# A change to a kernel

A Trainium2 kernel in raw Bass. Each change is traced through the code before it is run; then its result is given, and at the end why.

## The inputs

The reference program's inputs, by name, type and shape:

~~~text
x: float32 [32, 128, 128]
itok_B_0_2: int32 [32]
itok_B_0_7: int32 [32]
L0_cond_w1_nr: float32 [128, 128]
L0_cond_b1_nr: float32 [128]
L0_cond_w2_nr: float32 [128, 128]
L0_cond_b2_nr: float32 [128]
L0_cond_w1_tsr: float32 [128, 128]
L0_cond_b1_tsr: float32 [128]
L0_cond_w2_tsr: float32 [128, 128]
L0_cond_b2_tsr: float32 [128]
L0_cond_w1_sr: float32 [128, 256]
L0_cond_b1_sr: float32 [256]
L0_cond_w2_sr: float32 [256, 128]
L0_cond_b2_sr: float32 [128]
L0_cond_w3_sr: float32 [128, 128]
L0_cond_b3_sr: float32 [128]
L0_cond_gamma: float32 [128]
L0_cond_beta: float32 [128]
L1_cond_Wi: float32 [8, 128, 512]
L1_cond_bi: float32 [8, 512]
L1_cond_Wo: float32 [8, 512, 128]
L1_cond_bo: float32 [8, 128]
L1_cond_gamma: float32 [8, 128]
L1_cond_beta: float32 [8, 128]
~~~

## The kernel

This version passes the check below.

~~~python
from contextlib import ExitStack
import concourse.bass as bass
from concourse import mybir
P = 128
G = 4
ALU = mybir.AluOpType
ACT = mybir.ActivationFunctionType
F32 = mybir.dt.float32
F32R = mybir.dt.float32r
I32 = mybir.dt.int32
EPS0 = 1e-5
EPS1 = 1e-12
def conditional_then_expert_layers(nc, x, indices, w0, rows0, cols0_dram, wi, wo, b_hid_dram, rows1, out):
    N, S, H = x.shape
    _, E, I = wi.shape
    NG = N // G
    KI = I // P
    BR = 4
    NR, TSR, SR = range(3)
    AHEAD = 3
    assert S == P and H == P and I == 4 * P and NG % 2 == 0 and NG >= 6
    assert w0.shape == (H, 9 * H) and rows0.shape == (5 * H,) and rows1.shape == (3 * E * H,)
    with ExitStack() as ctx:
        def sb(name, shape, dt=F32):
            return ctx.enter_context(nc.sbuf_tensor(name, shape, dt))
        def psum(name, shape):
            return ctx.enter_context(nc.psum_tensor(name, shape, F32))
        def sem(name):
            return ctx.enter_context(nc.semaphore(name))
        ident = sb("ident", [P, P])
        raw_idx = sb("raw_idx", [P, 2, N], I32)
        idx_tmp = sb("idx_tmp", [1, 2, N], I32)
        is_sr = sb("is_sr", [P, N + G], I32)
        sr_mask = sb("sr_mask", [P, G], I32)
        branch = sb("branch", [1, N + 2 * G], I32)
        expert_of = sb("expert_of", [1, N], I32)
        x_in = sb("x_in", [P, 2, G, H])
        tok = sb("tok", [P, N, H])
        n_tok = sb("n_tok", [P, 2, G, H])
        x1T = sb("x1T", [P, G + N, S])
        w_in = sb("w_in", [P, 4, H])
        w_first = sb("w_first", [P, 2, G, H])
        w_last = sb("w_last", [P, BR, H])
        w_mid = sb("w_mid", [P, 2, H])
        gb0_row = sb("gb0_row", [P, 2, H])
        cols0 = sb("cols0", [P, 7])
        SR_HI, MID, GAMMA, BETA = range(3, 7)
        b_last = sb("b_last", [P, BR, H])
        wi_sb = sb("wi_sb", [P, E, I])
        wo_sb = sb("wo_sb", [P, E, KI, H])
        b_hid = sb("b_hid", [P, E, KI])
        w_hid = sb("w_hid", [P, 4, I])
        bo_row = sb("bo_row", [P, E, H])
        g1_row = sb("g1_row", [P, E, H])
        be1_row = sb("be1_row", [P, E, H])
        xT = sb("xT", [P, G, S])
        h_lo = sb("h_lo", [P, 2, G, S])
        h_hi = sb("h_hi", [P, G, S])
        h_sr = sb("h_sr", [P, G, S])
        hidT = sb("hidT", [P, 2, KI, S])
        stats0 = sb("stats0", [P, G, 6])
        mv0 = sb("mv0", [P, 2, G, 2])
        var0 = sb("var0", [P, 2, G])
        rstd0 = sb("rstd0", [P, 2, G])
        stats1 = sb("stats1", [P, 2, 6])
        mv1 = sb("mv1", [P, 2, 2, 2])
        var1 = sb("var1", [P, 2, 2])
        rstd1 = sb("rstd1", [P, 2, 2])
        eps0 = sb("eps0", [P, G])
        eps1 = sb("eps1", [P, 2])
        gelu_fetched = sb("gelu_fetched", [P, 1])
        minus_half = sb("minus_half", [P, G])
        p_xT = psum("p_xT", [P, G, S])
        p_hT = [psum(f"p_hT{k}", [P, G, S]) for k in range(2)]
        p_mid = psum("p_mid", [P, G, S])
        p_last = psum("p_last", [P, G, H])
        p_x1T = psum("p_x1T", [P, G, S])
        p_hid = [psum(f"p_hid{k}", [P, I]) for k in range(2)]
        p_out = (p_mid, p_xT)
        idx_loaded = sem("idx_loaded")
        x_loaded = [sem(f"x_loaded{k}") for k in range(2)]
        tok_start_loaded = sem("tok_start_loaded")
        tok_rest_loaded = sem("tok_rest_loaded")
        w_in_loaded = sem("w_in_loaded")
        cols0_loaded = sem("cols0_loaded")
        b_last_loaded = sem("b_last_loaded")
        b_hid_loaded = sem("b_hid_loaded")
        w0_loaded = sem("w0_loaded")
        wi_loaded = sem("wi_loaded")
        wo_loaded = sem("wo_loaded")
        bo_loaded = sem("bo_loaded")
        rows_loaded = sem("rows_loaded")
        zeroed = sem("zeroed")
        ident_made = sem("ident_made")
        idx_step = sem("idx_step")
        idx_ready = sem("idx_ready")
        psum_cleared = sem("psum_cleared")
        xT_done = sem("xT_done")
        xT_copied = sem("xT_copied")
        w_first_ready = sem("w_first_ready")
        lo_done = sem("lo_done")
        hi_done = sem("hi_done")
        h_ready = sem("h_ready")
        mid_done = sem("mid_done")
        sr_ready = sem("sr_ready")
        mask_ready = sem("mask_ready")
        selected = sem("selected")
        last_done = sem("last_done")
        xb_ready = sem("xb_ready")
        y_ready = sem("y_ready")
        stats0_ready = sem("stats0_ready")
        mv0_ready = sem("mv0_ready")
        var0_ready = sem("var0_ready")
        rstd0_ready = sem("rstd0_ready")
        n_ready = sem("n_ready")
        residual_ready = sem("residual_ready")
        x1T_done = sem("x1T_done")
        x1T_copied = sem("x1T_copied")
        bo_ready = sem("bo_ready")
        biased = sem("biased")
        w_hid_ready = sem("w_hid_ready")
        hid_done = sem("hid_done")
        hidT_ready = sem("hidT_ready")
        o_done = sem("o_done")
        r_ready = sem("r_ready")
        stats1_ready = sem("stats1_ready")
        mv1_ready = sem("mv1_ready")
        var1_ready = sem("var1_ready")
        rstd1_ready = sem("rstd1_ready")
        centred = sem("centred")
        y1_ready = sem("y1_ready")
        stored = sem("stored")
        sp_passed = sem("sp_passed")
        dve_passed = sem("dve_passed")
        x_dram = x.rearrange("(g j) s h -> g s j h", j=G)
        out_dram = out.rearrange("(g j) s h -> g s j h", j=G)
        def wait_alone(eng, s, value, passed):
            eng.wait_ge(s, value)
            eng.sem_inc(passed, 1)
        def group(t, g):
            return t[:, bass.ds(g * G, G), :]
        registers = {}
        def load_values(eng, name, src, first, count, top):
            for k in range(count):
                if f"{name}{k}" not in registers:
                    registers[f"{name}{k}"] = eng.alloc_register(f"{name}{k}")
            regs = [registers[f"{name}{k}"] for k in range(count)]
            eng.load(regs, src[0:1, bass.ds(first, count)])
            return regs, lambda k: eng.snap(regs[k], min_val=0, max_val=top)
        block = ctx.enter_context(nc.Block())
        def row(ap, first, n, parts=P):
            return ap[first:first + n].rearrange("(a n) -> a n", a=1).broadcast_to([parts, n])
        def flat(t):
            return t.rearrange("p a h -> p (a h)")
        W0 = 3 * 16
        ROWS = 2 * 16
        ZEROED = 6
        FIRST, LAST = 3, NG - 2
        @block.sync
        def _(sp):
            def load_x(g, par):
                if g > 1:
                    sp.wait_ge(xT_done, g - 1)
                sp.dma_start(x_in[:, par], x_dram[g]).then_inc(x_loaded[par], 16)
            def token_major(first, count):
                return x[first * G:(first + count) * G].rearrange("n s h -> s n h")
            load_x(0, 0)
            sp.dma_start(flat(w_in[:]), w0[:, 0:4 * H]).then_inc(w_in_loaded, 16)
            load_x(1, 1)
            sp.dma_start(flat(w_mid[:]), w0[:, 7 * H:9 * H]).then_inc(w0_loaded, 16)
            sp.dma_start(flat(b_last[:, 0:3, :]), row(rows0, 0, 3 * H)).then_inc(b_last_loaded, 16)
            sp.dma_start(flat(w_last[:, 0:3, :]), w0[:, 4 * H:7 * H]).then_inc(w0_loaded, 16)
            sp.dma_start(tok[:, 0:2 * G, :], token_major(0, 2)).then_inc(tok_start_loaded, 16)
            sp.dma_start(flat(gb0_row[:]), row(rows0, 3 * H, 2 * H)).then_inc(w0_loaded, 16)
            sp.dma_start(b_hid[:], b_hid_dram).then_inc(b_hid_loaded, 16)
            load_x(2, 0)
            load_x(3, 1)
            sp.dma_start(tok[:, 2 * G:N, :], token_major(2, NG - 2)).then_inc(tok_rest_loaded, 16)
            sp.dma_start(flat(bo_row[:]), row(rows1, 0, E * H)).then_inc(bo_loaded, 16)
            load_x(4, 0)
            load_x(5, 1)
            sp.dma_start(wi_sb[:], wi).then_inc(wi_loaded, 16)
            for g in range(6, NG):
                load_x(g, g % 2)
            sp.dma_start(wo_sb[:], wo).then_inc(wo_loaded, 16)
            for k, t in enumerate((g1_row, be1_row)):
                sp.dma_start(flat(t[:]), row(rows1, (k + 1) * E * H, E * H)).then_inc(rows_loaded, 16)
            with sp.Fori(0, NG - 1) as g:
                wait_alone(sp, y1_ready, g * G + G, sp_passed)
                sp.dma_start(out_dram[bass.ds(g, 1)].rearrange("a s j h -> (a s) j h"),
                             group(tok, g)).then_inc(stored, 16)
            for first in (N - G, N - G + 2):
                sp.wait_ge(y1_ready, first + 2)
                sp.dma_start(out[first:first + 2].rearrange("n s h -> s n h"), tok[:, first:first + 2, :]).then_inc(stored, 16)
            sp.wait_ge(stored, 16 * (NG + 1))
        @block.gpsimd
        def _(pool):
            nc.gpsimd.memset(ident[:], 0.0).then_inc(zeroed, 1)
            pool.wait_ge(zeroed, 1)
            nc.gpsimd.affine_select(out=ident[:], in_=ident[:], compare_op=ALU.not_equal, fill=1.0, base=0,
                                    pattern=[[-1, P]], channel_multiplier=1).then_inc(ident_made, 1)
            nc.gpsimd.memset(b_last[:, 3, :], 0.0).then_inc(zeroed, 1)
            nc.gpsimd.memset(w_last[:, 3, :], 0.0).then_inc(zeroed, 1)
            nc.gpsimd.memset(minus_half[:], -0.5).then_inc(zeroed, 1)
            nc.gpsimd.memset(eps0[:], EPS0).then_inc(zeroed, 1)
            nc.gpsimd.memset(eps1[:], EPS1).then_inc(zeroed, 1)
            nc.gpsimd.memset(n_tok[:, 1], 0.0).then_inc(n_ready, G)
            pool.wait_ge(zeroed, ZEROED)
            def add_last_bias(g):
                _, br = load_values(pool, "pool_br", branch, g * G, G, BR - 1)
                for j in range(G):
                    at = tok[:, bass.ds(g * G + j, 1), :]
                    nc.gpsimd.tensor_tensor(out=at, in0=at, in1=b_last[:, bass.ds(br(j), 1), :], op=ALU.add).then_inc(xb_ready, 1)
            def invert_deviation0(g, par):
                pool.wait_ge(mv0_ready, g * G + G)
                nc.gpsimd.tensor_tensor(out=var0[:, par, :], in0=mv0[:, par, :, 1], in1=eps0[:], op=ALU.add).then_inc(var0_ready, 1)
                pool.wait_ge(var0_ready, g + 1)
                nc.gpsimd.tensor_tensor(out=rstd0[:, par, :], in0=var0[:, par, :], in1=minus_half[:], op=ALU.pow).then_inc(rstd0_ready, 1)
            def residual(g, par):
                pool.wait_ge(n_ready, g * G + 2 * G)
                nc.gpsimd.tensor_tensor(out=group(tok, g), in0=n_tok[:, par],
                                        in1=gb0_row[:, 0:1, :].broadcast_to([P, G, H]), op=ALU.mult).then_inc(residual_ready, 1)
            def add_bo(i, e):
                nc.gpsimd.tensor_tensor(out=tok[:, bass.ds(i, 1), :], in0=tok[:, bass.ds(i, 1), :],
                                        in1=bo_row[:, bass.ds(e, 1), :], op=ALU.add).then_inc(biased, 1)
            def invert_deviation1(u, par):
                if not isinstance(u, int) or u > 1:
                    pool.wait_ge(y1_ready, 2 * u - 2)
                pool.wait_ge(mv1_ready, 2 * u + 2)
                nc.gpsimd.tensor_tensor(out=var1[:, par, :], in0=mv1[:, par, :, 1], in1=eps1[:], op=ALU.add).then_inc(var1_ready, 1)
                pool.wait_ge(var1_ready, u + 1)
                nc.gpsimd.tensor_tensor(out=rstd1[:, par, :], in0=var1[:, par, :], in1=minus_half[:, 0:2], op=ALU.pow).then_inc(rstd1_ready, 1)
            def step(g, par):
                if not isinstance(g, int) or g < NG - 1:
                    add_last_bias(g + 1)
                invert_deviation0(g, par)
                residual(g - 1, 1 - par)
            pool.wait_ge(idx_ready, 1)
            pool.wait_ge(b_last_loaded, 16)
            pool.wait_ge(tok_start_loaded, 16)
            add_last_bias(0)
            add_last_bias(1)
            pool.wait_ge(tok_rest_loaded, 16)
            invert_deviation0(0, 0)
            pool.wait_ge(w0_loaded, W0)
            step(1, 1)
            pool.wait_ge(bo_loaded, 16)
            nc.gpsimd.tensor_tensor(out=bo_row[:], in0=bo_row[:], in1=gb0_row[:, 1:2, :].broadcast_to([P, E, H]),
                                    op=ALU.add).then_inc(bo_ready, 1)
            step(2, 0)
            with pool.Fori(FIRST, LAST, 2) as g:
                step(g, 1)
                step(g + 1, 0)
            pool.wait_ge(residual_ready, 2)
            pool.wait_ge(bo_ready, 1)
            def group_step(q, first=False):
                _, ex = load_values(pool, "pool_ex", expert_of, q * G, G, E - 1)
                for j in range(G):
                    add_bo(q * G + j, ex(j))
                    if j % 2 == 1 and not first:
                        invert_deviation1(2 * q - 4 + j // 2, j // 2)
            group_step(0, True)
            step(NG - 1, 1)
            residual(NG - 1, 1)
            group_step(1, True)
            group_step(2)
            pool.wait_ge(residual_ready, NG)
            with pool.Fori(3, NG) as q:
                group_step(q)
            for u in range(2 * NG - 4, 2 * NG):
                invert_deviation1(u, u % 2)
        @block.tensor
        def _(pe):
            def transpose_x(g, par):
                pe.wait_ge(x_loaded[par], 8 * (g - par) + 16)
                for j in range(G):
                    mm = nc.tensor.transpose(p_xT[:, j, :], x_in[:, par, j, :], ident[:])
                mm.then_inc(xT_done, 1)
            def transpose_n(g, par):
                pe.wait_ge(n_ready, g * G + 2 * G)
                if isinstance(g, int) and g >= NG - 4:
                    pe.wait_ge(x1T_copied, g + 1)
                for j in range(G):
                    mm = nc.tensor.transpose(p_x1T[:, j, :], n_tok[:, par, j, :], ident[:])
                mm.then_inc(x1T_done, 1)
            def load_branches(g, par):
                return load_values(pe, f"pe_br{par}_", branch, g * G, G, BR - 1)
            def first_product(g, par, after_mid=True):
                pe.wait_ge(w_first_ready, g * G + G)
                pe.wait_ge(xT_copied, g + 1)
                for j in range(G):
                    mm = nc.tensor.matmul(p_hT[0][:, j, :], w_first[:, par, j, :], xT[:, j, :], start=True, stop=True)
                    if j == 0 and after_mid:
                        mm.then_inc(mid_done, 1)
                mm.then_inc(lo_done, 1)
                nc.tensor.matmul(flat(p_hT[1][:]), w_in[:, 3, :], flat(xT[:]), start=True, stop=True).then_inc(hi_done, 1)
            def mid_product(g, par, c):
                for j in range(G):
                    with pe.If_eq(c[j], SR):
                        pe.wait_ge(h_ready, (G + 1) * (g + 1))
                        nc.tensor.matmul(p_mid[:, j, :], w_mid[:, 0, :], h_lo[:, par, j, :], start=True, stop=False)
                        nc.tensor.matmul(p_mid[:, j, :], w_mid[:, 1, :], h_hi[:, j, :], start=False, stop=True)
            def last_product(g, par, c):
                pe.wait_ge(selected, g + 1)
                for j in range(G):
                    slot = bass.ds(pe.snap(c[j], min_val=0, max_val=BR - 1), 1)
                    mm = nc.tensor.matmul(p_last[:, j, :], h_lo[:, par, j, :], flat(w_last[:, slot, :]), start=True, stop=True)
                mm.then_inc(last_done, 1)
            def step(g, par, transpose_back=True):
                before = branches[1 - par]
                mid_product(g - 1, 1 - par, before)
                first_product(g, par)
                if not isinstance(g, int) or g < NG - 1:
                    transpose_x(g + 1, 1 - par)
                load_branches(g, par)
                if transpose_back:
                    transpose_n(g - 4, par)
                last_product(g - 1, 1 - par, before)
            def keep_warm(count):
                for _ in range(count):
                    nc.tensor.transpose(p_x1T[:, 0, :], ident[:], ident[:])
            pe.wait_ge(ident_made, 1)
            keep_warm(9)
            transpose_x(0, 0)
            keep_warm(7)
            pe.wait_ge(w_in_loaded, 16)
            first_product(0, 0, after_mid=False)
            transpose_x(1, 1)
            pe.wait_ge(idx_ready, 1)
            branches = [load_branches(g, g)[0] for g in range(2)]
            pe.wait_ge(w0_loaded, W0)
            pe.wait_ge(psum_cleared, 1)
            pe.wait_ge(zeroed, ZEROED)
            step(1, 1, False)
            step(2, 0, False)
            with pe.Fori(FIRST, LAST, 2) as g:
                step(g, 1)
                step(g + 1, 0)
            step(NG - 1, 1)
            def hidden(i, slot, par, after_mid=False):
                pe.wait_ge(w_hid_ready, i + 1)
                for k in range(KI):
                    cols = slice(k * P, (k + 1) * P)
                    mm = nc.tensor.matmul(p_hid[par][:, cols], w_hid[:, slot, cols], flat(x1T[:, bass.ds(G + i, 1), :]),
                                          start=True, stop=True)
                    if k == 0 and after_mid:
                        mm.then_inc(mid_done, 1)
                mm.then_inc(hid_done, 1)
            def output(i, j, e):
                for k in range(KI):
                    if k % 2 == 0:
                        pe.wait_ge(hidT_ready, KI * i + k + 2)
                    mm = nc.tensor.matmul(p_out[j // 2][:, j % 2, :], hidT[:, j % 2, k, :],
                                          wo_sb[:, bass.ds(e, 1), k, :].rearrange("p a h -> p (a h)"),
                                          start=(k == 0), stop=(k == KI - 1))
                mm.then_inc(o_done, 1)
            mid_product(NG - 1, 1, branches[1])
            hidden(0, 0, 0, after_mid=True)
            hidden(1, 1, 1)
            transpose_n(NG - 4, 0)
            last_product(NG - 1, 1, branches[1])
            _, e0 = load_values(pe, "pe_e0_", expert_of, 0, G - 1, E - 1)
            pe.wait_ge(wo_loaded, 16)
            def group_step(q, first=False, last=False):
                for j in range(G):
                    i = q * G + j
                    if j == G - 1 and not first and not last:
                        pe.wait_ge(x1T_copied, NG + 1)
                    if j < G - 1 + (not last) and not (first and j == 0):
                        hidden(i + 1, (j + 1) % 4, (j + 1) % 2)
                    if first and j > 0:
                        transpose_n(NG - G + j, j % 2)
                    if j % 2 == 0 and not first:
                        pe.wait_ge(r_ready, 2 * q + j // 2 - 1)
                    if j == G - 1:
                        load_values(pe, "pe_ex", expert_of, i, 1 if last else G, E - 1)
                    output(i, j, e0(j) if first and j < G - 1 else pe.snap(registers[f"pe_ex{(j + 1) % G}"], min_val=0, max_val=E - 1))
            group_step(0, first=True)
            with pe.Fori(1, NG - 1) as q:
                group_step(q)
            group_step(NG - 1, last=True)
        @block.scalar
        def _(act):
            act.dma_start(flat(raw_idx[:]), indices.rearrange("(a b) n -> a (b n)", a=1).broadcast_to([P, 2 * N])).then_inc(idx_loaded, 16)
            act.dma_start(cols0[:], cols0_dram).then_inc(cols0_loaded, 16)
            act.wait_ge(zeroed, ZEROED)
            nc.scalar.activation(gelu_fetched[:], eps0[:, 0:1], ACT.Gelu)
            def copy_xT(g):
                act.wait_ge(xT_done, g + 1)
                nc.scalar.copy(xT[:], p_xT[:]).then_inc(xT_copied, 1)
            def gelu_in(g, par):
                _, br = load_values(act, "act_br", branch, g * G, G, BR - 1)
                act.wait_ge(lo_done, g + 1)
                for j in range(G):
                    nc.scalar.activation(h_lo[:, par, j:j + 1, :], p_hT[0][:, j:j + 1, :], ACT.Gelu,
                                         bias=cols0[:, bass.ds(br(j), 1)]).then_inc(h_ready, 1)
                act.wait_ge(hi_done, g + 1)
                nc.scalar.activation(h_hi[:], p_hT[1][:], ACT.Gelu, bias=cols0[:, SR_HI:SR_HI + 1]).then_inc(h_ready, 1)
            def gelu_mid(g):
                act.wait_ge(mid_done, g + 1)
                nc.scalar.activation(h_sr[:], p_mid[:], ACT.Gelu, bias=cols0[:, MID:MID + 1]).then_inc(sr_ready, 1)
            def copy_x1T(g):
                act.wait_ge(x1T_done, g + 2)
                nc.scalar.activation(group(x1T, g + 1), p_x1T[:], ACT.Identity, bias=cols0[:, BETA:BETA + 1],
                                     scale=cols0[:, GAMMA:GAMMA + 1]).then_inc(x1T_copied, 1)
            def step(g, par, transpose_back=True):
                gelu_mid(g - 1)
                gelu_in(g, par)
                if transpose_back:
                    copy_x1T(g - 4)
                copy_xT(g + 1)
            copy_xT(0)
            act.wait_ge(idx_ready, 1)
            act.wait_ge(cols0_loaded, 16)
            gelu_in(0, 0)
            copy_xT(1)
            step(1, 1, False)
            step(2, 0, False)
            with act.Fori(FIRST, LAST, 2) as g:
                step(g, 1)
                step(g + 1, 0)
            _, ex = load_values(act, "act_e0_", expert_of, 0, G, E - 1)
            def place_w_hid(i):
                nc.scalar.copy(w_hid[:, i:i + 1, :], wi_sb[:, bass.ds(ex(i), 1), :]).then_inc(w_hid_ready, 1)
            gelu_mid(NG - 2)
            gelu_in(NG - 1, 1)
            act.wait_ge(wi_loaded, 16)
            place_w_hid(0)
            place_w_hid(1)
            copy_x1T(NG - 5)
            gelu_mid(NG - 1)
            place_w_hid(2)
            place_w_hid(3)
            act.wait_ge(b_hid_loaded, 16)
            def gelu_hidden(i, par, e):
                act.wait_ge(hid_done, i + 1)
                for k in range(KI):
                    nc.scalar.activation(hidT[:, par, k, :], p_hid[par][:, k * P:(k + 1) * P], ACT.Gelu,
                                         bias=b_hid[:, bass.ds(e, 1), k]).then_inc(hidT_ready, 1)
            def group_step(q, first=False):
                _, ex = load_values(act, "act_ex", expert_of, q * G, G, E - 1)
                for j in range(G):
                    gelu_hidden(q * G + j, j % 2, ex(j))
                    if first:
                        copy_x1T(NG - G + j)
            group_step(0, first=True)
            with act.Fori(1, NG) as q:
                group_step(q)
        @block.vector
        def _(dve):
            dve.wait_ge(idx_loaded, 16)
            nc.vector.tensor_scalar(idx_tmp[:, 0, :], raw_idx[0:1, 0, :], 0, 8, ALU.is_lt, ALU.mult).then_inc(idx_step, 1)
            nc.vector.tensor_scalar(idx_tmp[:, 1, :], raw_idx[0:1, 1, :], 0, E, ALU.is_lt, ALU.mult).then_inc(idx_step, 1)
            nc.vector.tensor_scalar(branch[:, 0:N], raw_idx[0:1, 0, :], 0, 3, ALU.max, ALU.min).then_inc(idx_step, 1)
            dve.wait_ge(idx_step, 3)
            nc.vector.tensor_tensor(branch[:, 0:N], branch[:, 0:N], idx_tmp[:, 0, :], ALU.add).then_inc(idx_step, 1)
            nc.vector.tensor_tensor(expert_of[:], raw_idx[0:1, 1, :], idx_tmp[:, 1, :], ALU.add).then_inc(idx_step, 1)
            nc.vector.memset(branch[:, N:N + 2 * G], 0).then_inc(idx_step, 1)
            dve.wait_ge(idx_step, 6)
            nc.vector.tensor_scalar(branch[:, 0:N], branch[:, 0:N], 3, None, ALU.min).then_inc(idx_step, 1)
            nc.vector.tensor_scalar(expert_of[:], expert_of[:], 0, E - 1, ALU.max, ALU.min).then_inc(idx_step, 1)
            dve.wait_ge(idx_step, 8)
            nc.vector.nop().then_inc(idx_ready, 1)
            def place_w_first(g, par):
                _, br = load_values(dve, "dve_br", branch, g * G, G, BR - 1)
                for j in range(G):
                    nc.vector.tensor_copy(w_first[:, par, j:j + 1, :], w_in[:, bass.ds(br(j), 1), :]).then_inc(w_first_ready, 1)
            dve.wait_ge(w_in_loaded, 16)
            place_w_first(0, 0)
            nc.vector.memset(p_mid[:], 0.0).then_inc(psum_cleared, 1)
            place_w_first(1, 1)
            nc.vector.tensor_scalar(is_sr[:, 0:N], raw_idx[:, 0, :], SR, None, ALU.is_equal).then_inc(idx_step, 1)
            nc.vector.memset(is_sr[:, N:N + G], 0).then_inc(idx_step, 1)
            dve.wait_ge(idx_step, 10)
            def select(g, par):
                wait_alone(dve, sr_ready, g + 1, dve_passed)
                nc.vector.copy_predicated(h_lo[:, par], sr_mask[:, :, None].broadcast_to([P, G, S]), h_sr[:]).then_inc(selected, 1)
            def set_mask(g):
                if not isinstance(g, int) or g > 0:
                    dve.wait_ge(selected, g)
                nc.vector.tensor_copy(sr_mask[:], is_sr[:, bass.ds(g * G, G)]).then_inc(mask_ready, 1)
            def norm0(g, par):
                dve.wait_ge(rstd0_ready, g + 1)
                for j in range(G):
                    nc.vector.tensor_scalar(n_tok[:, par, j:j + 1, :], tok[:, bass.ds(g * G + j, 1), :],
                                            mv0[:, par, j, 0:1], rstd0[:, par, j:j + 1],
                                            ALU.subtract, ALU.mult).then_inc(n_ready, 1)
            def step(g, par):
                dve.wait_ge(last_done, g + 1)
                dve.wait_ge(xb_ready, g * G + G)
                nc.vector.tensor_tensor(group(tok, g), p_last[:], group(tok, g), ALU.add).then_inc(y_ready, 1)
                wait_alone(dve, y_ready, g + 1, dve_passed)
                for j in range(G):
                    nc.vector.bn_stats(stats0[:, j, :], flat(tok[:, bass.ds(g * G + j, 1), :])).then_inc(stats0_ready, 1)
                if not isinstance(g, int) or g < NG - 1:
                    dve.wait_ge(mask_ready, g + 2)
                    select(g + 1, 1 - par)
                wait_alone(dve, stats0_ready, g * G + G, dve_passed)
                for j in range(G):
                    nc.vector.bn_aggr(mv0[:, par, j, :], stats0[:, j, :]).then_inc(mv0_ready, 1)
                if not isinstance(g, int) or g > 0:
                    norm0(g - 1, 1 - par)
                if not isinstance(g, int) or g < NG - 2:
                    set_mask(g + 2)
                if not isinstance(g, int) or g + 3 < NG:
                    place_w_first(g + 3, 1 - par)
            def place_w_hid(i, slot, e):
                if not isinstance(i, int) or i > 3:
                    dve.wait_ge(hid_done, i - 3)
                nc.vector.tensor_copy(w_hid[:, slot:slot + 1, :], wi_sb[:, bass.ds(e, 1), :]).then_inc(w_hid_ready, 1)
            dve.wait_ge(lo_done, 1)
            place_w_first(2, 0)
            set_mask(0)
            dve.wait_ge(mask_ready, 1)
            select(0, 0)
            set_mask(1)
            for g in range(FIRST):
                step(g, g % 2)
            with dve.Fori(FIRST, LAST, 2) as g:
                step(g, 1)
                step(g + 1, 0)
            step(NG - 1, 1)
            def pair_step(u, par, before=None, then=()):
                pair = tok[:, bass.ds(u * 2, 2), :]
                dve.wait_ge(o_done, 2 * u + 2)
                dve.wait_ge(biased, 2 * u + 2)
                nc.vector.tensor_tensor(pair, p_out[par][:, 0:2, :], pair, ALU.add).then_inc(r_ready, 1)
                if before is not None:
                    dve.wait_ge(mv1_ready, 2 * u)
                    centre(u - 1, 1 - par, before)
                for args in then[0:1]:
                    place_w_hid(*args)
                wait_alone(dve, r_ready, u + 1, dve_passed)
                for j in range(2):
                    nc.vector.bn_stats(stats1[:, j, :], flat(tok[:, bass.ds(2 * u + j, 1), :])).then_inc(stats1_ready, 1)
                for args in then[1:2]:
                    place_w_hid(*args)
                wait_alone(dve, stats1_ready, 2 * u + 2, dve_passed)
                for j in range(2):
                    nc.vector.bn_aggr(mv1[:, par, j, :], stats1[:, j, :]).then_inc(mv1_ready, 1)
                if before is not None:
                    scale(u - 1, 1 - par, before)
            def centre(u, par, e):
                for j in range(2):
                    rj = tok[:, bass.ds(2 * u + j, 1), :]
                    nc.vector.scalar_tensor_tensor(out=rj, in0=rj, scalar=mv1[:, par, j, 0:1],
                                                   in1=g1_row[:, bass.ds(e[j], 1), :],
                                                   op0=ALU.subtract, op1=ALU.mult).then_inc(centred, 1)
            def scale(u, par, e):
                dve.wait_ge(rstd1_ready, u + 1)
                dve.wait_ge(centred, 2 * u + 2)
                for j in range(2):
                    rj = tok[:, bass.ds(2 * u + j, 1), :]
                    nc.vector.scalar_tensor_tensor(out=rj, in0=rj, scalar=rstd1[:, par, j:j + 1],
                                                   in1=be1_row[:, bass.ds(e[j], 1), :],
                                                   op0=ALU.mult, op1=ALU.add).then_inc(y1_ready, 1)
            _, ex = load_values(dve, "dve_ex", expert_of, G, G - 1, E - 1)
            dve.wait_ge(w_hid_ready, G)
            dve.wait_ge(wi_loaded, 16)
            place_w_hid(4, 0, ex(0))
            dve.wait_ge(x1T_done, NG - 1)
            norm0(NG - 1, 1)
            dve.wait_ge(rows_loaded, ROWS)
            pair_step(0, 0, then=((5, 1, ex(1)), (6, 2, ex(2))))
            def group_step(q, last=False):
                n = G + AHEAD + (1 if last else G)
                _, ex = load_values(dve, "dve_ex", expert_of, q * G - G, n, E - 1)
                e = {k - G: ex(k) for k in range(n) if last or k < G or k >= G + AHEAD}
                first = q * G + AHEAD
                pair_step(2 * q - 1, 1, before=(e[-4], e[-3]),
                          then=((first, 3, e[3]),) if last else ((first, 3, e[3]), (first + 1, 0, e[4])))
                pair_step(2 * q, 0, before=(e[-2], e[-1]),
                          then=() if last else ((first + 2, 1, e[5]), (first + 3, 2, e[6])))
                return [e[j] for j in range(G)] if last else None
            with dve.Fori(1, NG - 1) as q:
                group_step(q)
            e = group_step(NG - 1, last=True)
            dve.wait_ge(mv1_ready, N - 2)
            centre(2 * NG - 2, 0, e[0:2])
            pair_step(2 * NG - 1, 1)
            scale(2 * NG - 2, 0, e[0:2])
            dve.wait_ge(mv1_ready, N)
            centre(2 * NG - 1, 1, e[2:4])
            scale(2 * NG - 1, 1, e[2:4])
def kernel(**inputs):
    import numpy as _np
    import concourse.bacc as _bacc
    from concourse import mybir as _mybir
    from concourse.bass_utils import run_bass_kernel_spmd as _run
    a0 = {k[len("L0_cond_"):]: _np.asarray(v) for k, v in inputs.items() if k.startswith("L0_cond_")}
    a1 = {k[len("L1_cond_"):]: _np.asarray(v) for k, v in inputs.items() if k.startswith("L1_cond_")}
    h = a0["w1_nr"].shape[0]
    laid_out = {
        "x": _np.asarray(inputs["x"]),
        "indices": _np.stack([_np.asarray(inputs["itok_B_0_2"]), _np.asarray(inputs["itok_B_0_7"])]),
        "w0": _np.concatenate([a0["w1_nr"], a0["w1_tsr"], a0["w1_sr"], a0["w2_nr"], a0["w2_tsr"], a0["w3_sr"],
                               a0["w2_sr"][:h], a0["w2_sr"][h:]], axis=1),
        "rows0": _np.concatenate([a0["b2_nr"], a0["b2_tsr"], a0["b3_sr"], a0["gamma"], a0["beta"]]),
        "cols0": _np.stack([a0["b1_nr"], a0["b1_tsr"], a0["b1_sr"][:h], a0["b1_sr"][h:], a0["b2_sr"],
                            a0["gamma"], a0["beta"]], axis=1),
        "wi": a1["Wi"].transpose(1, 0, 2),
        "wo": a1["Wo"].reshape(a1["Wo"].shape[0], -1, h, h).transpose(2, 0, 1, 3),
        "b_hid": a1["bi"].reshape(-1, a1["bi"].shape[1] // h, h).transpose(2, 0, 1),
        "rows1": _np.concatenate([a1["bo"].ravel(), a1["gamma"].ravel(), a1["beta"].ravel()]),
    }
    nc = _bacc.Bacc("TRN2", target_bir_lowering=False, num_devices=1)
    arrays, args = {}, []
    for name, a in laid_out.items():
        a = _np.ascontiguousarray(a)
        arrays[f"in_{name}_dram"] = a
        args.append(nc.dram_tensor(f"in_{name}_dram", a.shape, _mybir.dt.from_np(a.dtype), kind="ExternalInput").ap())
    args.append(nc.dram_tensor("out_0_dram", laid_out["x"].shape, _mybir.dt.float32, kind="ExternalOutput").ap())
    conditional_then_expert_layers(nc, *args)
    r = _run(nc, [arrays], core_ids=[0])
    return r.results[0]["out_0_dram"]
~~~

## The check

Each version is built for the chip and then run in the instruction-level simulator with its race detector on. The run must end, and the outputs must be finite and agree with the reference within bounds. A version can fail by a data race, a semaphore race, a deadlock, NaN or inf, wrong values, a read of memory that it has not written, or a refusal by the build. The simulator fills memory that was never written with NaN and refuses most reads of bytes that still belong to an earlier tile.

## Change 1, to the kernel above

~~~diff
--- before.py
+++ after.py
@@ -77,6 +77,7 @@
         p_x1T = psum("p_x1T", [P, G, S])
         p_hid = [psum(f"p_hid{k}", [P, I]) for k in range(2)]
         p_out = (p_mid, p_xT)
+        p_out_last = p_last
         idx_loaded = sem("idx_loaded")
         x_loaded = [sem(f"x_loaded{k}") for k in range(2)]
         tok_start_loaded = sem("tok_start_loaded")
@@ -101,7 +102,7 @@
         lo_done = sem("lo_done")
         hi_done = sem("hi_done")
         h_ready = sem("h_ready")
-        mid_done = sem("mid_done")
+        last_mid_done = sem("last_mid_done")
         sr_ready = sem("sr_ready")
         mask_ready = sem("mask_ready")
         selected = sem("selected")
@@ -285,14 +286,15 @@
                 mm.then_inc(x1T_done, 1)
             def load_branches(g, par):
                 return load_values(pe, f"pe_br{par}_", branch, g * G, G, BR - 1)
-            def first_product(g, par, after_mid=True):
-                pe.wait_ge(w_first_ready, g * G + G)
+            def first_product(g, par):
+                if not isinstance(g, int) or g > 0:
+                    pe.wait_ge(w_first_ready, g * G + G)
                 pe.wait_ge(xT_copied, g + 1)
                 for j in range(G):
+                    if isinstance(g, int) and g == 0:
+                        pe.wait_ge(w_first_ready, j + 1)
                     mm = nc.tensor.matmul(p_hT[0][:, j, :], w_first[:, par, j, :], xT[:, j, :], start=True, stop=True)
-                    if j == 0 and after_mid:
-                        mm.then_inc(mid_done, 1)
-                mm.then_inc(lo_done, 1)
+                    mm.then_inc(lo_done, 1)
                 nc.tensor.matmul(flat(p_hT[1][:]), w_in[:, 3, :], flat(xT[:]), start=True, stop=True).then_inc(hi_done, 1)
             def mid_product(g, par, c):
                 for j in range(G):
@@ -324,7 +326,7 @@
             transpose_x(0, 0)
             keep_warm(7)
             pe.wait_ge(w_in_loaded, 16)
-            first_product(0, 0, after_mid=False)
+            first_product(0, 0)
             transpose_x(1, 1)
             pe.wait_ge(idx_ready, 1)
             branches = [load_branches(g, g)[0] for g in range(2)]
@@ -344,13 +346,14 @@
                     mm = nc.tensor.matmul(p_hid[par][:, cols], w_hid[:, slot, cols], flat(x1T[:, bass.ds(G + i, 1), :]),
                                           start=True, stop=True)
                     if k == 0 and after_mid:
-                        mm.then_inc(mid_done, 1)
+                        mm.then_inc(last_mid_done, 1)
                 mm.then_inc(hid_done, 1)
-            def output(i, j, e):
+            def output(i, j, e, last=False):
+                out_at = p_out_last[:, 0, :] if last else p_out[j // 2][:, j % 2, :]
                 for k in range(KI):
                     if k % 2 == 0:
                         pe.wait_ge(hidT_ready, KI * i + k + 2)
-                    mm = nc.tensor.matmul(p_out[j // 2][:, j % 2, :], hidT[:, j % 2, k, :],
+                    mm = nc.tensor.matmul(out_at, hidT[:, j % 2, k, :],
                                           wo_sb[:, bass.ds(e, 1), k, :].rearrange("p a h -> p (a h)"),
                                           start=(k == 0), stop=(k == KI - 1))
                 mm.then_inc(o_done, 1)
@@ -374,7 +377,8 @@
                         pe.wait_ge(r_ready, 2 * q + j // 2 - 1)
                     if j == G - 1:
                         load_values(pe, "pe_ex", expert_of, i, 1 if last else G, E - 1)
-                    output(i, j, e0(j) if first and j < G - 1 else pe.snap(registers[f"pe_ex{(j + 1) % G}"], min_val=0, max_val=E - 1))
+                    output(i, j, e0(j) if first and j < G - 1 else pe.snap(registers[f"pe_ex{(j + 1) % G}"], min_val=0, max_val=E - 1),
+                           last=last and j == G - 1)
             group_step(0, first=True)
             with pe.Fori(1, NG - 1) as q:
                 group_step(q)
@@ -390,14 +394,20 @@
                 nc.scalar.copy(xT[:], p_xT[:]).then_inc(xT_copied, 1)
             def gelu_in(g, par):
                 _, br = load_values(act, "act_br", branch, g * G, G, BR - 1)
-                act.wait_ge(lo_done, g + 1)
-                for j in range(G):
+                if not isinstance(g, int):
+                    act.wait_ge(lo_done, g * G + G)
+                for j in range(G):
+                    if isinstance(g, int):
+                        act.wait_ge(lo_done, g * G + j + 1)
                     nc.scalar.activation(h_lo[:, par, j:j + 1, :], p_hT[0][:, j:j + 1, :], ACT.Gelu,
                                          bias=cols0[:, bass.ds(br(j), 1)]).then_inc(h_ready, 1)
                 act.wait_ge(hi_done, g + 1)
                 nc.scalar.activation(h_hi[:], p_hT[1][:], ACT.Gelu, bias=cols0[:, SR_HI:SR_HI + 1]).then_inc(h_ready, 1)
             def gelu_mid(g):
-                act.wait_ge(mid_done, g + 1)
+                if isinstance(g, int) and g == NG - 1:
+                    act.wait_ge(last_mid_done, 1)
+                else:
+                    act.wait_ge(lo_done, g * G + G + 1)
                 nc.scalar.activation(h_sr[:], p_mid[:], ACT.Gelu, bias=cols0[:, MID:MID + 1]).then_inc(sr_ready, 1)
             def copy_x1T(g):
                 act.wait_ge(x1T_done, g + 2)
@@ -508,7 +518,7 @@
                 if not isinstance(i, int) or i > 3:
                     dve.wait_ge(hid_done, i - 3)
                 nc.vector.tensor_copy(w_hid[:, slot:slot + 1, :], wi_sb[:, bass.ds(e, 1), :]).then_inc(w_hid_ready, 1)
-            dve.wait_ge(lo_done, 1)
+            dve.wait_ge(lo_done, G)
             place_w_first(2, 0)
             set_mask(0)
             dve.wait_ge(mask_ready, 1)
@@ -575,9 +585,21 @@
             with dve.Fori(1, NG - 1) as q:
                 group_step(q)
             e = group_step(NG - 1, last=True)
+            def add_last(i, src):
+                dve.wait_ge(o_done, i + 1)
+                dve.wait_ge(biased, i + 1)
+                nc.vector.tensor_tensor(tok[:, i, :], src, tok[:, i, :], ALU.add).then_inc(r_ready, 1)
+            dve.wait_ge(r_ready, 2 * NG - 1)
+            add_last(N - 2, p_out[1][:, 0, :])
             dve.wait_ge(mv1_ready, N - 2)
             centre(2 * NG - 2, 0, e[0:2])
-            pair_step(2 * NG - 1, 1)
+            add_last(N - 1, p_out_last[:, 0, :])
+            for j in range(2):
+                dve.wait_ge(r_ready, 2 * NG + j)
+                nc.vector.bn_stats(stats1[:, j, :], tok[:, N - 2 + j, :]).then_inc(stats1_ready, 1)
+            dve.wait_ge(stats1_ready, N)
+            for j in range(2):
+                nc.vector.bn_aggr(mv1[:, 1, j, :], stats1[:, j, :]).then_inc(mv1_ready, 1)
             scale(2 * NG - 2, 0, e[0:2])
             dve.wait_ge(mv1_ready, N)
             centre(2 * NG - 1, 1, e[2:4])
~~~

### Trace

1. The hunks, in order.
 - `p_out_last = p_last`: a second name for an existing bank.
 - `mid_done` becomes `last_mid_done`.
 - `first_product`: `lo_done` now rises once per matmul, four per group. For g = 0 each matmul waits `w_first_ready >= j + 1`. `mid_done` is gone.
 - `first_product(0, 0)`: its keyword is dropped.
 - `hidden` increments `last_mid_done`. `output` takes `last` and then writes `p_out_last[:, 0, :]`.
 - `group_step` on PE passes `last` for the final token only.
 - ACT: `gelu_in` waits `lo_done >= g*G+G` once for a register g, and `g*G+j+1` before each activation for an integer g. `gelu_mid` waits `lo_done` or `last_mid_done`.
 - DVE: `lo_done >= G` before `place_w_first(2, 0)`.
 - DVE tail: the last `pair_step` becomes `add_last(N-2)`, `centre`, `add_last(N-1)`, then statistics. Touches `p_xT`, `p_last`, `tok`, `stats1`, `mv1`, `r_ready`.

2. Space and names. No PSUM tensor is added: `p_xT`, two `p_hT`, `p_mid`, `p_last`, `p_x1T` and two `p_hid` fill eight banks of 2 KiB. The three users of `mid_done` were `first_product`, `hidden` and `gelu_mid`, and all are rewritten, so no stale name remains.

3. `lo_done` counts. After `first_product(g)` the value is 4(g+1). `gelu_mid(0)` waits 5, which is the j = 0 matmul of `first_product(1)`, the instruction that formerly raised `mid_done` to 1. In the loop, `gelu_mid(g-1)` at g = 3 waits 2*4+4+1 = 13, the first matmul of group 3. At the end `gelu_mid(NG-2)` waits 4(NG-1)+1, met by group NG-1. `gelu_mid(NG-1)` would need a group NG, and takes `last_mid_done >= 1` from `hidden(0, 0, 0, after_mid=True)` instead. Only PE increments either semaphore, and the Trainium skill states that MATMULs complete in program order. Each count therefore means one specific instruction.

4. Does `mid_product(g)` still finish before `gelu_mid(g)`? It precedes `first_product(g+1)` on PE, and in-order completion covers it. It closes as before.

5. First group on PE. DVE runs `place_w_first(0, 0)` with four increments, so waits 1, 2, 3 and 4 are met one copy at a time. Nothing in those copies depends on PE, so there is no cycle. `place_w_first(2, 0)` overwrites `w_first` slot 0 and now waits `lo_done >= 4`, which is all four readers. Group 1 waits `w_first_ready >= 8`; correct.

6. `p_hT[0]` under the new waits. The tensor is `[P, G, S]` in fp32: 4 * 128 * 4 = 2048 bytes per partition, one whole bank, with j choosing a 512-byte column range. For an integer g the ACT code is now `act.wait_ge(lo_done, g * G + j + 1)` followed by `nc.scalar.activation(h_lo[:, par, j:j + 1, :], p_hT[0][:, j:j + 1, :], ...)`. At g = 0, j = 0 the wait is 1. PE meanwhile waits only `w_first_ready >= 2` and writes `p_hT[0][:, 1, :]`. Does anything order that write against the ACT read of `p_hT[0][:, 0, :]`? PE's waits in `first_product(0, 0)` are `xT_copied >= 1`, already met, and `w_first_ready`, raised by DVE copies that never wait for ACT's reads. ACT's read does not wait for `lo_done >= 2`. Neither side waits for the other.

7. Bytes against banks. The bytes are disjoint, so no value is overwritten. The Trainium skill's PSUM page, however, says TensorE writing and ScalarE reading one bank in one 32-partition quadrant at the same time raises `PSUM_COLLISION`, disjoint columns included, and can spoil the read. Both accesses span all 128 partitions, hence all four quadrants of the same bank.

8. Can they overlap in time at group 0? After `lo_done` reaches 1, ACT begins an activation with a pointer bias, about 280 ns plus 128 * 0.833 ns by the skill's figures. DVE copies of 128 fp32 elements are short, so `w_first_ready` reaches 2 soon after 1 and the j = 1 matmul can start inside that activation. ACT could be late through `cols0_loaded`, but that is a possibility and not an edge. The same pattern then repeats for j = 1 against j = 2 and j = 2 against j = 3.

9. Groups 1, 2 and NG-1 use the integer branch too. ACT first runs `gelu_mid(g-1)`, which waits only for the first matmul of group g and reads 512 columns of `p_mid`. PE probably finishes the other three during it, though no wait says so. Middle groups, with g a register, wait `g * G + G`, so the full bank is written first. The exposed places are the integer groups, and group 0 has no `gelu_mid` in front of it.

10. Reuse of `p_hT[0]` by the next group. `first_product(g+1)` waits `xT_copied >= g+2`, and `copy_xT(g+1)` follows `gelu_in(g)` on ACT. That cross-group edge is intact.

11. The final outputs. `output(N-2)` writes `p_xT[:, 0, :]` after `r_ready >= 2(NG-1)+1-1 = 2NG-2`, which covers pair 2NG-3, the last reader of `p_xT`. `output(N-1)` writes `p_last[:, 0, :]`. The last reader of `p_last` is DVE's `step(NG-1)`, issued before every pair addition whose `r_ready` PE has waited for, and whose `y_ready` DVE itself waited for. `add_last(N-2)` waits `o_done >= N-1` and reads `p_xT` while PE may be writing `p_last`: two different banks. This split is clean.

12. `r_ready` in the tail. Pairs 0 to 2NG-2 give 2NG-1. `add_last(N-2)` gives 2NG and `add_last(N-1)` gives 2NG+1; the loop waits 2NG and 2NG+1. PE's highest wait is 2NG-2, so no wait is starved. `biased >= N-1` and `>= N` match Pool's N increments.

13. `stats1` and `mv1`. `mv1_ready >= N-2` precedes the new `bn_stats`, so the previous aggregates have read `stats1`. Each pair adds 2 to `stats1_ready`, so `>= N` is exactly reached. `mv1[:, 1]` was last read by Pool and by `centre(2NG-3)`; `scale(2NG-3)` waited `rstd1_ready >= 2NG-2` and `centred`. Pool's final `invert_deviation1` waits `mv1_ready >= N`, which the two new `bn_aggr` supply. `centre(2NG-2)` touches tokens N-4 and N-3, apart from N-2 and N-1. The removed `wait_alone` calls have plain waits in their place.

14. Weighing. Counts, deadlock, values and the tail all close. One fault remains: ACT reads the `p_hT[0]` bank after matmul j while PE writes j+1 into that bank, with no edge between them. It is first met at group 0, before the changed `gelu_mid` and the tail. Data would be right by bytes alone, so a pass needs a schedule that separates them or a detector blind to banks; the check counts a bank conflict as a data race. The forecast is a PSUM bank conflict on `p_hT0`.

Verdict before the run: it fails with a data race (chance of passing: 24 in 100).

### Result

The version failed with a data race.

~~~text
PsumBankConflict: PSUM bank conflict (core 0): Activation READ(p_hT0) and the earlier PE WRITE(p_hT0) both use PSUM bank 1, partitions 0-31, and nothing orders them: the earlier instruction is PE instruction #24 and engine Activation is only synchronized with PE instructions through #21.
Prior Instruction I-781 :  PE Matmult wait:S[w_first_ready]>=4 out=[dt.float32@p_hT0_set+384:[[512, 128], [1, 128]]] in=[dt.float32@xT_set+384:[[512, 128], [1, 128]], dt.float32@w_first_set+384:[[1024, 128], [1, 128]]] start_tensor_calc=True stop_tensor_calc=True tile_size=(128, 128) tile_position=(0, 0)  update:S[lo_done]++1
Current Instruction I-1893 : ACT Activation out=[dt.float32@h_lo_set:[[1024, 128], [1, 128]]] in=[dt.float32@p_hT0_set:[[512, 128], [1, 128]], dt.float32@cols0_set:R[Activation_tmp_1891][[7, 128], [1, 1]], 1, 0] func=ActivationFunctionType.Gelu  update:S[h_ready]++1
~~~

## Trying a fix

Step 6 found this fault. The Activation read is j = 0; PE #24, at `p_hT0_set+384` with `w_first_ready` >= 4, is j = 3. Synchronization through #21 is `lo_done` >= 1. Every integer group must wait for all four writes, as register groups do.

~~~diff
--- before.py
+++ after.py
@@ -395,9 +395,6 @@
             def gelu_in(g, par):
                 _, br = load_values(act, "act_br", branch, g * G, G, BR - 1)
-                if not isinstance(g, int):
-                    act.wait_ge(lo_done, g * G + G)
-                for j in range(G):
-                    if isinstance(g, int):
-                        act.wait_ge(lo_done, g * G + j + 1)
+                act.wait_ge(lo_done, g * G + G)
+                for j in range(G):
                     nc.scalar.activation(h_lo[:, par, j:j + 1, :], p_hT[0][:, j:j + 1, :], ACT.Gelu,
                                          bias=cols0[:, bass.ds(br(j), 1)]).then_inc(h_ready, 1)
~~~

At group 0 ACT now waits `lo_done` >= 4, the j = 3 matmul, so all four writes of the bank precede its first read; groups 1, 2 and NG-1 gain the same edge. PE needs only DVE copies and `xT_copied`, already given, so no cycle appears. The remaining risk is the rewritten DVE tail, which this run never reached: `r_ready`, `stats1_ready` and the two output banks close on a recount. Chance of passing: 91 in 100.

The patched version passed the check.

The patched version passed, though not on a chip: the bank conflict is gone, and the first group's `w_first_ready` waits, the `gelu_mid` counts and the rewritten tail ran with it, none of them tested alone. The patch cures the fault. It gives up the start of `gelu_in` after a group's first matmul in groups 0, 1, 2 and NG-1. Everything else of the change stays, and the printed code shows no other place to mend.

## Why change 1 failed

The deciding rule is in the message and on the Trainium skill's PSUM page: accesses by two engines to one bank and quadrant need an order, even at disjoint columns. The original kernel had that order because it raised `lo_done` once per group, after the fourth matmul.

A chip is exposed too: by that page, overlapping accesses raise `PSUM_COLLISION`, and colliding reads mostly return wrong data. Not run on a chip.

The trace in hindsight. The forecast was right. Step 6 decided it, and step 7 supplied the bank rule. Step 6 argues from the j = 1 write; the reported j = 3 write lacks the same edge.

The relative timing in step 8 and the "probably" in step 9 were estimates, and the verdict did not need them. The schedule that step 14 allows for would not have brought a pass: the message goes by the missing synchronization, not by the times of the two accesses.

The patched version keeps the per-matmul `lo_done`, the `gelu_mid` counts, `last_mid_done` and the `p_last` tail. Its pass agrees with steps 3, 4 and 11 to 13 as far as the check goes. The later integer groups that step 9 calls exposed get the full wait as well; no run shows them failing on their own.

To carry over. When one wait for a whole PSUM tile is split into per-slice waits, check whether the slices share a bank in any 32-partition quadrant. If they do, the reader on another engine must be ordered against the writes to the remaining slices too, not only its own.
